# A change to a kernel

A Trainium2 kernel in Tile for eight cores. Each change is traced through the code before it is run; then its result is given, and at the end why.

## The inputs

From the reference program:

~~~python
kernel_name = 'mk_cond_resid_d2_seqx_r4_6558fc'
~~~

The reference program's inputs, by name, type and shape, before any split over the cores:

~~~text
x: bfloat16 [2, 1024, 256]
cond_256: bfloat16 [2, 64]
L0_cond_q_right: bfloat16 [4, 64]
L0_cond_spectral_gate: bfloat16 [1, 1, 1, 64]
L1_cond_Wq: bfloat16 [256, 256]
L1_cond_Wk: bfloat16 [256, 256]
L1_cond_Wv: bfloat16 [256, 256]
L1_cond_Wo: bfloat16 [256, 256]
L1_cond_g1w: bfloat16 [256, 64]
L1_cond_g1b: bfloat16 [256]
L1_cond_b1w: bfloat16 [256, 64]
L1_cond_b1b: bfloat16 [256]
L1_cond_g2w: bfloat16 [256, 64]
L1_cond_g2b: bfloat16 [256]
L1_cond_b2w: bfloat16 [256, 64]
L1_cond_b2b: bfloat16 [256]
L1_cond_gate_w: bfloat16 [1024, 256]
L1_cond_hid_w: bfloat16 [1024, 256]
L1_cond_out_w: bfloat16 [256, 1024]
~~~

## The kernel

This version passes the check below. Lines that stand in the diff are not repeated here, as marked.

~~~python
import ml_dtypes
import numpy as np
from contextlib import ExitStack
import concourse.bass as bass
from concourse import mybir
from concourse.libnrt import PhysicalAddress
from concourse.replica_groups import get_dma_mask_from_physical, logical_to_physical_core_id
BF = mybir.dt.bfloat16
F32 = mybir.dt.float32
I32 = mybir.dt.int32
ACT = mybir.ActivationFunctionType
OP = mybir.AluOpType
AX = mybir.AxisListType
ET = mybir.EngineType
D_LO, D_HI = 1e-20, 1e30
def input_shard_spec():
    own = ("core_b", "hbm")
    return {
        "x": ("core_a", own, None),
        "L1_cond_gate_w": (own, None),
        "L1_cond_hid_w": (own, None),
        "L1_cond_out_w": (None, own),
    }
C_ID, C_DG, C_EYE, C_MSK, C_SEL = 0, 128, 192, 200, 208
N_SEL = 32
C_END = C_SEL + 2 * N_SEL
def _const_table():
    ls = np.array([[0, -1, -1, -1], [1, 0, -1, 1], [1, 1, 0, -1], [1, -1, 1, 0]], np.float32)
    rx = np.zeros((4, 4, 4), np.float32)
    rx[0] = np.eye(4)
    rx[1] = [[0, -1, 0, 0], [1, 0, 0, 0], [0, 0, 0, 1], [0, 0, -1, 0]]
    rx[2] = [[0, 0, -1, 0], [0, 0, 0, -1], [1, 0, 0, 0], [0, 1, 0, 0]]
    rx[3] = [[0, 0, 0, -1], [0, 0, 1, 0], [0, -1, 0, 0], [1, 0, 0, 0]]
    rx[1:] *= -1.0
    tab = np.zeros((128, C_END), np.float32)
    tab[:, C_ID:C_ID + 128] = np.eye(128)
    eye = np.eye(4)
    for p in range(128):
        jj = p // 64
        tab[p, C_DG + p % 64] = 1.0
        for i in range(4):
            for jt in range(2):
                tab[p, C_EYE + i * 2 + jt] = eye[i, 2 * jt + jj]
        tab[p, C_MSK + p // 16] = 0.25
    for jj in range(2):
        s = tab[:, C_SEL + jj * N_SEL:]
        s[0, 0:16] = eye.reshape(16)
        s[1, 0:16] = ls.reshape(16)
        for i in range(4):
            for jt in range(2):
                s[2 + i, 16 + jt * 4:20 + jt * 4] = rx[i].T[2 * jt + jj]
        s[0, 24] = s[1, 25] = 1.0
        for i in range(4):
            s[2 + i, 28 + i] = 1.0
    return tab
def kernel(tc, ins, outs):
    nc = tc.nc
    x = ins["x"].rearrange("b t d -> (b t) d")
    out = outs[0].rearrange("b t d -> (b t) d")
    W = lambda n: ins["L1_cond_" + n]
    table = nc.inline_tensor(_const_table().astype(ml_dtypes.bfloat16), name="const_table")
    pe, a, v, g, sp = nc.tensor, nc.scalar, nc.vector, nc.gpsimd, nc.sync
    with ExitStack() as es:
        cp = es.enter_context(tc.tile_pool(name="cp", bufs=1))
        wk = es.enter_context(tc.tile_pool(name="wk", bufs=2))
        pp = es.enter_context(tc.tile_pool(name="pp", bufs=7))
        ps = es.enter_context(tc.tile_pool(name="ps", bufs=1, space=bass.MemoryType.PSUM))
        ct = lambda shape, dt, name: cp.tile(shape, dt, name=name)
        wt_ = lambda shape, dt, name: wk.tile(shape, dt, tag=name, name=name)
        ntile = [0]
        def bank(b, nb=1):
            ntile[0] += 1
# ... lines 73 to 86 stand in the diff
        gt = ct([1, 64], BF, "gt")
        tab = ct([128, C_END], BF, "tab")
        xs = ct([128, 2, 256], BF, "xs")
        gw = ct([128, 4, 2, 64], BF, "gw")
        gb = ct([128, 4, 2], BF, "gb")
        tb = ct([128, 64], BF, "tb")
        wn = {n: ct([128, 2, 256], BF, n) for n in ["Wq", "Wk", "Wv", "Wo", "gate_w", "hid_w", "out_w"]}
        qp = lambda n: W(n).rearrange("(q p) d -> p q d", p=128)
        qb = lambda n: W(n).rearrange("(q p) -> p q", p=128)
        sp.dma_start(out=tab[:], in_=table[:, :])
        a.dma_start(out=qn[0:2], in_=ins["cond_256"][:, :])
        sp.dma_start(out=qn[2:6], in_=ins["L0_cond_q_right"][:, :])
        a.dma_start(out=gt[:], in_=ins["L0_cond_spectral_gate"].rearrange("a b c d -> (a b c) d"))
        a.dma_start(out=wn["Wv"][:], in_=qp("Wv"))
        a.preload_act_table_set("natural_log_exp_and_others")
        sp.dma_start(out=xs[:], in_=x.rearrange("(q p) d -> p q d", p=128))
        for i, n in enumerate(["g1", "b1"]):
            g.dma_start(out=gw[:, i], in_=qp(n + "w"))
        for i, n in enumerate(["g1", "b1"]):
            g.dma_start(out=gb[:, i], in_=qb(n + "b"))
        bat = sp.snap(sp.partition_id() // 4)
        sp.dma_start(out=tb[:], in_=ins["cond_256"][bass.ds(bat, 1), :].partition_broadcast(128))
        sp.dma_start(out=wn["Wq"][:], in_=qp("Wq"))
        sp.dma_start(out=wn["Wk"][:], in_=qp("Wk"))
        for n in ["gate_w", "hid_w", "out_w", "Wo"]:
            sp.dma_start(out=wn[n][:], in_=qp(n))
        for i, n in ((2, "g2"), (3, "b2")):
            sp.dma_start(out=gw[:, i], in_=qp(n + "w"))
            sp.dma_start(out=gb[:, i], in_=qb(n + "b"))
        ident = tab[:, C_ID:C_ID + 128]
        jk = ct([128, 512], BF, "jk")
        VA = ct([128, 544], BF, "VA")
        VAv = VA[:].rearrange("p (k h d) -> p k h d", k=2, h=16)
        v.memset(jk[:], 0.0)
        jones = ct([128, 128], BF, "jones")
        v.memset(jones[:], 1.0)
        mean = ct([128, 128], BF, "mean")
        v.memset(mean[:], 1.0 / 256)
        mhalf = ct([128, 1], F32, "mhalf")
        v.memset(mhalf[:], -0.5)
        v.memset(VAv[:, :, :, 16:17], 1.0)
        epsn = ct([128, 1], F32, "epsn")
        epsq = ct([128, 1], F32, "epsq")
        v.memset(epsn[:], 1e-6)
        v.memset(epsq[:], 1e-8)
        def warm(k, tile, n=512):
            for _ in range(k):
                pe.matmul(tile[:, 0:n], jk[:, 0:128], jk[:, 0:n], start=True, stop=True)
        oJ = bank(7)
        warm(5, oJ)
        mf = ct([128, 8], F32, "mf")
        g.tensor_copy(mf[:], tab[:, C_MSK:C_MSK + 8])
        tq = bank(0)
        for jj in range(2):
            r = slice(64 * jj, 64 * jj + 64)
            pe.matmul(tq[r, 0:N_SEL], qn[:], tab[0:6, C_SEL + jj * N_SEL:C_SEL + (jj + 1) * N_SEL],
                      start=True, stop=True)
        tg = bank(1)
        for jj in range(2):
            r = slice(64 * jj, 64 * jj + 64)
            pe.matmul(tg[r, 0:1], gt[:], jones[0:1, 0:1], start=True, stop=True)
        qs = ct([128, N_SEL], F32, "qs")
        v.tensor_copy(qs[:], tq[:, 0:N_SEL])
        sq = ct([128, 2, 4], F32, "sq")
        q8 = qs[:, 24:32].rearrange("p (a b) -> p a b", a=2)
        v.tensor_mul(sq[:], q8, q8)
        nn = ct([128, 2], F32, "nn")
        lnn = ct([128, 2], F32, "lnn")
        lns = ct([128, 1], F32, "lns")
        rs = ct([128, 1], F32, "rs")
        prod = ct([128, 4, 2, 4], F32, "prod")
        Lb = qs[:, 0:16].rearrange("p (i o k) -> p i o k", i=4, o=1).broadcast_to([128, 4, 2, 4])
        Rb = qs[:, 16:24].rearrange("p (o j k) -> p o j k", o=1, j=2).broadcast_to([128, 4, 2, 4])
        M8 = ct([128, 8], F32, "M8")
        v.tensor_reduce(nn[:], sq[:], AX.X, OP.add)
        a.activation(lnn[:], nn[:], ACT.Ln, bias=epsq[:], accum_out=lns[:])
        a.activation(rs[:], lns[:], ACT.Exp, scale=-0.5)
        v.tensor_tensor(prod[:], Lb, Rb, OP.mult)
        v.tensor_reduce(M8[:].rearrange("p (i j) -> p i j", i=4), prod[:], AX.X, OP.add)
        v.tensor_scalar(M8[:], M8[:], tg[:, 0:1], None, OP.mult)
        M = ct([128, 4, 2], BF, "M")
        v.scalar_tensor_tensor(M[:].rearrange("p i j -> p (i j)"), M8[:], rs[:], tab[:, C_EYE:C_EYE + 8],
                               OP.mult, OP.add)
        A = ct([128, 2, 256], BF, "A")
        A2 = ct([128, 2, 256], BF, "A2")
        dg = tab[:, C_DG:C_DG + 64].rearrange("p (o c) -> p o c", o=1).broadcast_to([128, 4, 64])
        for jt in range(2):
            v.tensor_tensor(A[:, jt].rearrange("p (i c) -> p i c", i=4), dg,
                            M[:, :, jt:jt + 1].broadcast_to([128, 4, 64]), OP.mult)
        gains, gprods, bbs = [], [], []
        def gain_products(s):
            gp = ct([128, 4, 64], F32, f"gprod{s}")
            g.tensor_tensor(gp[:], gw[:, 2 * s:2 * s + 2].rearrange("p a q d -> p (a q) d"),
                            tb[:].rearrange("p (o d) -> p o d", o=1).broadcast_to([128, 4, 64]), OP.mult)
            gprods.append(gp)
        def gain_sums(s):
            gs = ct([128, 4], F32, f"gs{s}")
            v.tensor_reduce(gs[:], gprods[s][:], AX.X, OP.add)
            v.tensor_tensor(gs[:], gs[:], gb[:, 2 * s:2 * s + 2].rearrange("p a q -> p (a q)"), OP.add)
            gains.append(gs)
        gain_products(0)
        def transpose4(src, t16):
            for i in range(2):
                for q in range(2):
                    pe.transpose(t16[:, i * 256 + q * 128:i * 256 + q * 128 + 128],
                                 src[:, q, i * 128:(i + 1) * 128], ident)
        flat = lambda t: t.rearrange("p a b -> p (a b)")
        xT = ct([128, 2, 256], BF, "xT")
        wt = {n: ct([128, 2, 256], BF, n + "T") for n in ["Wq", "Wk", "Wv", "Wo"]}
        FW = ct([128, 3, 512], BF, "FW")
        warm(1, oJ)
        t = bank(2)[:].bitcast(BF)
        transpose4(xs, t)
        warm(3, oJ, 256)
        a.copy(flat(xT[:]), t[:, 0:512])
        tq16 = bank(3)[:].bitcast(BF)
        tk16 = bank(2)[:].bitcast(BF)
        KT = ct([128, 2, 256], BF, "KT")
        Qs = ct([128, 2, 2, 128], BF, "Qs")
        QP = ct([128, 2, 2, 8, 128], BF, "QP")
        xn = ct([128, 2, 256], BF, "xn")
        tsl = [slice(q * 128, (q + 1) * 128) for q in range(2)]
        x1T = [bank(4 + q)[:, 0:256] for q in range(2)]
        tv16 = bank(6)[:].bitcast(BF)
        def mean_square(dst, sqs):
            for i in range(2):
                pe.matmul(dst, mean[:], sqs[:, i * 128:(i + 1) * 128], start=i == 0, stop=i == 1)
        def ln_exp(src, eps, name):
            ln = wt_([128, 128], F32, "ln")
            inv = wt_([128, 128], F32, name)
            a.activation(ln[:], src, ACT.Ln, bias=eps)
            a.activation(inv[:], ln[:], ACT.Exp, scale=-0.5)
            return inv
        for q in range(2):
            for c in range(2):
                for i in range(2):
                    pe.matmul(x1T[q][:, c * 128:(c + 1) * 128], A[:, i, c * 128:(c + 1) * 128], xT[:, i, tsl[q]],
                              start=i == 0, stop=i == 1)
        sqs = [wt_([128, 256], BF, "sqs") for q in range(2)]
        for q in range(2):
            a.activation(sqs[q][:], x1T[q], ACT.Square)
        transpose4(wn["Wq"], tq16)
        ms = [bank(0)[:, 0:128], bank(1)[:, 0:128]]
        mean_square(ms[0], sqs[0])
        transpose4(wn["Wk"], tk16)
        mean_square(ms[1], sqs[1])
        gain_sums(0)
        v.tensor_copy(flat(wt["Wq"][:]), tq16[:, 0:512])
        bbb = ct([128, 2, 128], BF, "bbb")
        for i in range(2):
            g.tensor_scalar(bbb[:, i], jones[:], gains[0][:, 2 + i:3 + i], None, OP.mult)
        v.tensor_copy(flat(wt["Wk"][:]), tk16[:, 0:512])
        t7 = bank(7)
        inv1 = [ln_exp(ms[q], epsn[:], "inv") for q in range(2)]
        transpose4(wn["Wv"], tv16)
        warm(3, t7, 256)
        a.copy(flat(wt["Wv"][:]), tv16[:, 0:512])
        def own_xn(q, chunks=(0, 1)):
            for i in chunks:
                v.scalar_tensor_tensor(xn[:, i, tsl[q]], x1T[q][:, i * 128:(i + 1) * 128], gains[0][:, i:i + 1],
                                       inv1[q][:], OP.mult, OP.mult)
        pr = {}
        def bias_proj(nm, c, dst):
            for i in range(2):
                pe.matmul(dst, wt[nm][:, i, c * 128:(c + 1) * 128], bbb[:, i], start=i == 0, stop=False)
        def own_proj(q, nm, c, dst):
            for i in range(2):
                pe.matmul(dst, wt[nm][:, i, c * 128:(c + 1) * 128], xn[:, i, tsl[q]], start=False, stop=i == 1)
        def q_masks(lt, c, hs, eng):
            for h in hs:
                if eng is a:
                    a.activation(QP[:, lt, c, h], Qs[:, lt, c], ACT.Copy, scale=mf[:, h:h + 1])
                else:
                    eng.tensor_scalar(QP[:, lt, c, h], Qs[:, lt, c], tab[:, C_MSK + h:C_MSK + h + 1], None, OP.mult)
        def own_v(q, t):
            for i in range(2):
                pe.matmul(t[:, 0:256], bbb[:, i], wt["Wv"][:, i], start=i == 0, stop=False)
            for i in range(2):
                pe.matmul(t[:, 0:256], xn[:, i, tsl[q]], wt["Wv"][:, i], start=False, stop=i == 1)
        def own_v_out(vb):
            v.tensor_copy(VAv[:, :, :, 0:16], vb[:].rearrange("p (k h d) -> p k h d", k=2, h=16))
        def keys(slot, c, kt):
            if slot == 0:
                return KT[:, c, kt * 128:(kt + 1) * 128]
            return KR[:, slot - 1, c * 256 + kt * 128:c * 256 + kt * 128 + 128]
        def vals(slot, kt, h):
            if slot == 0:
                return VAv[:, kt, h, :]
            return VR[:, slot - 1, kt * 272 + h * 17:kt * 272 + h * 17 + 17]
# ... lines 276 to 315 stand in the diff
            transpose4(wn[nm], t16)
        def weight_out(nm):
            dst = flat(wt["Wo"][:]) if nm == "Wo" else FW[:, ("gate_w", "hid_w", "out_w").index(nm)]
            v.tensor_copy(dst, twt[nm][:, 0:512])
        def arms(engines):
            for arm in tc.SwitchCoreId(engines, n=512):
                r = arm.logical % 8
                yield arm, r, lambda d: logical_to_physical_core_id(
                    (arm.logical - r + d) % 128, arm.node_id_4, trn_type="TRN2")
        def send_to_batch(pairs, sem):
            for arm, r, phys in arms([ET.Pool]):
                for s in range(1, 4):
                    dst = phys(r // 4 * 4 + (r + s) % 4)
                    pa = PhysicalAddress.from_phys(dst, node_id=arm.node_id_4)
                    mask = get_dma_mask_from_physical(arm.pa.phys, dst)
                    for src, land_ in pairs:
                        cc.remote_dma(land_[:, 3 - s], src, remote_sem=sem, pid=pa.pnc, routing_id=pa.rid,
                                      dma_engine_mask=mask)
        OT = ct([128, 2, 256], BF, "OT")
# ... lines 335 to 453 stand in the diff
        def part(nm, i):
            for q in range(2):
                pe.transpose(twt[nm][:, i * 256 + q * 128:i * 256 + q * 128 + 128],
                             wn[nm][:, q, i * 128:(i + 1) * 128], ident)
# ... lines 458 to 474 stand in the diff
        bias_proj("Wq", 1, qc1)
        own_xn(0)
        own_proj(0, "Wk", 0, kc0)
        own_proj(0, "Wq", 0, qc0)
        own_proj(0, "Wq", 1, qc1)
        own_xn(1, (0,))
        a.copy(KT[:, 0, tsl[0]], kc0)
        v.tensor_copy(Qs[:, 0, 0], qc0)
        kc1 = bank(4)
        bias_proj("Wk", 1, kc1[:, tsl[0]])
        own_proj(0, "Wk", 1, kc1[:, tsl[0]])
        q_masks(0, 0, range(3), v)
        q_masks(0, 0, (3, 4, 5), a)
        own_xn(1, (1,))
        kr = bank(6)
        bias_proj("Wk", 0, kr[:, 0:128])
        vb = bank(2)
        for i in range(2):
            pe.matmul(vb[:, 0:256], bbb[:, i], wt["Wv"][:, i], start=i == 0, stop=False)
        scores(0)
        own_proj(1, "Wk", 0, kr[:, 0:128])
        q_masks(0, 0, (6, 7), v)
        v.tensor_copy(KT[:, 0, tsl[1]], kr[:, 0:128])
        v.tensor_copy(Qs[:, 0, 1], qc1)
        bias_proj("Wk", 1, kc1[:, tsl[1]])
        own_proj(1, "Wk", 1, kc1[:, tsl[1]])
        scores(1)
        q_masks(0, 1, range(4), v)
        q_masks(0, 1, (5, 6, 7), g)
        v.tensor_copy(KT[:, 1], kc1[:, 0:256])
        for i in range(2):
            pe.matmul(vb[:, 0:256], xn[:, i, tsl[0]], wt["Wv"][:, i], start=False, stop=i == 1)
        t7 = t7[:].bitcast(BF)
        for i in range(n):
            probs(i)
            if i + 2 < n:
                scores(i + 2)
            if i == 0:
                own_v(1, vb[:, 256:512])
                q_masks(0, 1, (4,), v)
                own_v_out(vb)
            if i == 1:
                qr = bank(5)
                for c in range(2):
                    bias_proj("Wq", c, qr[:, c * 128:(c + 1) * 128])
                    own_proj(1, "Wq", c, qr[:, c * 128:(c + 1) * 128])
                v.tensor_copy(Qs[:, 1], qr[:, 0:256].rearrange("p (c l) -> p c l", c=2))
                q_masks(1, 0, range(8), v)
                q_masks(1, 1, range(4), v)
            if i == 2:
# ... lines 525 to 531 stand in the diff
                send_to_batch(((KT[:].rearrange("p c m -> p (c m)"), KR), (VA[:], VR)), kvsem)
                q_masks(1, 1, range(4, 8), g)
                cc.wait_inc(kvsem, 6 * 16, acquire=[KR[:], VR[:]])
                gain_products(1)
                g.tensor_scalar(A2[:], A[:], 2.0, None, OP.mult)
            if i == 8:
# ... lines 538 to 602 stand in the diff
            for lt in range(2):
                O[lt] = bank(6 + lt)
                for h in range(16):
                    c, hh = h // 8, h % 8
                    S = bank(3 * (h % 2), 2)
                    for s in range(4):
                        mv = KT[:, c, :] if s == 0 else KR[:, s - 1, c * 256:c * 256 + 256]
                        pe.matmul(S[:, s * 256:(s + 1) * 256], QP[:, lt, c, hh], mv, start=True, stop=True)
                    mx = wt_([128, 1], F32, "mx")
                    v.tensor_reduce(mx[:], S[:], AX.X, OP.max)
                    v.tensor_scalar(mx[:], mx[:], -1.0, None, OP.mult)
                    P = pp.tile([128, 1536], BF, tag="P", name="P")
                    a.activation(P[:, 0:1024], S[:], ACT.Exp, bias=mx[:])
                    t16 = bank(2 + 3 * (h % 2))[:].bitcast(BF)
                    for k in range(8):
                        pe.transpose(t16[:, k * 128:(k + 1) * 128], P[:, k * 128:(k + 1) * 128], ident)
                    PT = pp.tile([128, 1536], BF, tag="P", name="PT")
                    v.tensor_copy(PT[:, 0:1024], t16)
# ... lines 621 to 627 stand in the diff
                T.h1()
                T.square_act()
# ... lines 630 to 660 stand in the diff
~~~

## The check

Each version is built for the chip and then run in the instruction-level simulator with its race detector on. The run must end, and the outputs must be finite and agree with the reference within bounds. A version can fail by a data race, a semaphore race, a deadlock, NaN or inf, wrong values, a read of memory that it has not written, or a refusal by the build. The simulator fills memory that was never written with NaN and refuses most reads of bytes that still belong to an earlier tile. Tile gives a tile its slot at its first write; tiles of one tag take their slots in the order in which the code first writes them, while other ready work may be reordered; a deadlock over slots is found when the kernel is built. The race detector takes semaphore waits and drains, with what follows from them, as order. Queue order serves between TensorE's matmuls and transposes, except in the row-tile case below; on another engine it does not order a compute instruction's write after an earlier compute instruction's read, whatever the distance. It also counts as data races, when nothing orders them, two engines on one PSUM bank and 32-partition quadrant, reads included; two matmuls from different row tiles of one tiling mode into one bank and quadrant; and two Pool instructions in which different Q7 cores both read or both write the same 16 partitions, the cores being counted from each operand's start partition. A wait on an engine's compute instruction covers its earlier compute instructions. Most reads of SBUF or PSUM bytes last written under another tensor's name are refused, padding included.

## Change 1, to the kernel above

~~~diff
--- before.py
+++ after.py
@@ -73,14 +73,14 @@
             return ps.tile([128, 512 * nb], F32, name=f"ps{ntile[0]}", offset=b * 2048)
         landA = ct([128, 8, 256], BF, "landA")
         landB = ct([128, 8, 258], BF, "landB")
-        landR = ct([128, 8, 256], BF, "landR")
+        landR = ct([128, 8, 512], BF, "landR")
         v.memset(landB[:, :, 256:257], 1.0)
         KR = ct([128, 3, 512], BF, "KR")
         VR = ct([128, 3, 544], BF, "VR")
         FR = ct([128, 3, 1536], BF, "FR")
         cc = es.enter_context(tc.collective(replica_groups=[list(range(8))],
-                                            shared_outs=[landA[:], landB[:], landR[:], KR[:], VR[:], FR[:]], sems=5))
-        kvsem, fsem, semA, semB, semR = cc.sems
+                                            shared_outs=[landA[:], landB[:], landR[:], KR[:], VR[:], FR[:]], sems=6))
+        kvsem, fsem, semA, semB, semC, semR = cc.sems
         main = tc.manual_schedule(engines={ET.PE, ET.Activation, ET.DVE, ET.Pool, ET.SP})
         main.__enter__()
         qn = ct([6, 64], BF, "qn")
@@ -276,40 +276,72 @@
         def fw(n, s):
             j = ("gate_w", "hid_w", "out_w").index(n)
             return (FW[:, j] if s == 0 else FR[:, s - 1, j * 512:(j + 1) * 512]).rearrange("p (i m) -> p i m", i=2)
-        own = [[(0, kt, 0, 0, hf) for kt in range(2) for hf in range(2)] +
-               [(0, kt, 0, 1, hf) for hf in range(2) for kt in range(2)],
-               [(0, kt, 1, c, hf) for c in range(2) for hf in range(2) for kt in range(2)]]
-        rem = [[(s, kt, lt, c, hf) for s in range(1, 4) for kt in range(2) for c in range(2) for hf in range(2)]
-               for lt in range(2)]
-        units = own[0] + own[1] + rem[0] + rem[1]
-        sizes = [1, 1, 2, 2, 2] + [2, 3, 3] + [3] * 8 + [3] * 7 + [2, 1]
+        ownA = [(0, kt, 0, hf) for kt in range(2) for hf in range(2)] + [(0, kt, 1, hf) for hf in range(2) for kt in range(2)]
+        remA = [(s, kt, c, hf) for s in range(1, 4) for kt in range(2) for c in range(2) for hf in range(2)]
         tiles, k = [], 0
-        for w in sizes:
-            tiles.append(units[k:k + w])
+        for w in [1, 1, 2, 2, 2]:
+            tiles.append(ownA[k:k + w])
             k += w
+        pair0 = len(tiles)
+        tiles += [[(0, kt, sub, 0, 8)] for sub in range(2) for kt in range(2)]
+        tiles += [remA[k:k + 3] for k in range(0, 24, 3)]
+        iA = len(tiles) - 1
+        rem = [(s, kt) for s in range(1, 4) for kt in range(2)]
+        tiles += [[(s, kt, 0, 0, 8)] for s, kt in rem]
+        iB = len(tiles) - 1
+        tiles += [[(s, kt, 1, 0, 8)] for s, kt in rem[:-1]] + [[rem[-1] + (1, h, 4)] for h in (0, 4)]
         n = len(tiles)
-        St, Pt, O, ndone = {}, {}, {}, {0: 0, 1: 0}
-        tile_of = {u: (i, j) for i, us in enumerate(tiles) for j, u in enumerate(us)}
+        St, Pt, O = {}, {}, {}
+        ndone, nall = {"A": 0, "B": 0, "C": 0}, {"A": 128, "B": 64, "C": 64}
+        def paired(i):
+            return len(tiles[i][0]) == 5
+        def width(i):
+            return 128 * tiles[i][0][4] if paired(i) else 512 * len(tiles[i])
         def scores(i):
-            S = St[i] = bank(3 * (i % 2), len(tiles[i]))
-            for j, (s, kt, lt, c, hf) in enumerate(tiles[i]):
+            S = St[i] = bank(3 * (i % 2), (width(i) + 511) // 512)
+            if paired(i):
+                (s, kt, sub, h0, nh), = tiles[i]
+                for c in range(2):
+                    pe.matmul(S[:, c * nh * 64:(c + 1) * nh * 64].rearrange("p (h l) -> p h l", h=nh), keys(s, c, kt),
+                              QP[:, 1, c, h0:h0 + nh, sub * 64:sub * 64 + 64], start=True, stop=True)
+                return
+            for j, (s, kt, c, hf) in enumerate(tiles[i]):
                 pe.matmul(S[:, j * 512:(j + 1) * 512], keys(s, c, kt),
-                          QP[:, lt, c, hf * 4:hf * 4 + 4].rearrange("p h l -> p (h l)"), start=True, stop=True)
+                          QP[:, 0, c, hf * 4:hf * 4 + 4].rearrange("p h l -> p (h l)"), start=True, stop=True)
         def probs(i):
-            w = len(tiles[i]) * 512
-            P = Pt[i] = pp.tile([128, 1536], BF, tag="P", name="P")
-            a.activation(P[:, 0:w], St.pop(i)[:, 0:w], ACT.Exp)
-        def weighted(us):
-            for u in us:
-                s, kt, lt, c, hf = u
-                i, j = tile_of[u]
-                if lt not in O:
-                    O[lt] = bank(6 + lt)
+            if paired(i) and tiles[i][0][0] == 0:
+                P = ct([128, 1024], BF, f"P{i}")
+            else:
+                P = pp.tile([128, 1536], BF, tag="P", name="P")
+            Pt[i] = P
+            src, dst = St.pop(i)[:, 0:width(i)], P[:, 0:width(i)]
+            if paired(i):
+                src = src.rearrange("p (c h l) -> p c h l", c=2, l=64)
+                dst = dst.rearrange("p (h c l) -> p c h l", c=2, l=64)
+            a.activation(dst, src, ACT.Exp)
+        def weighted(i):
+            key = "BC"[tiles[i][0][2]] if paired(i) else "A"
+            if key not in O:
+                O[key] = bank({"A": 6, "B": 7, "C": 2}[key])
+            if paired(i):
+                (s, kt, sub, h0, nh), = tiles[i]
+                P = Pt[i][:, 0:nh * 128].rearrange("p (h m) -> p h m", h=nh)
+                if s == 0:
+                    V = VAv[:, kt]
+                else:
+                    V = VR[:, s - 1, kt * 272:(kt + 1) * 272].rearrange("p (h d) -> p h d", h=16)
+                V = V.rearrange("p (c h) d -> p h c d", c=2)
+                for h in range(h0, h0 + nh):
+                    pe.matmul(O[key][:, h * 34:(h + 1) * 34].rearrange("p (c d) -> p c d", c=2), P[:, h - h0], V[:, h],
+                              start=ndone[key] == 0, stop=ndone[key] == nall[key] - 1)
+                    ndone[key] += 1
+                return
+            for j, (s, kt, c, hf) in enumerate(tiles[i]):
                 for hh in range(4):
                     h = c * 8 + hf * 4 + hh
-                    pe.matmul(O[lt][:, h * 17:(h + 1) * 17], Pt[i][:, j * 512 + hh * 128:j * 512 + hh * 128 + 128],
-                              vals(s, kt, h), start=ndone[lt] == 0, stop=ndone[lt] == 127)
-                    ndone[lt] += 1
+                    pe.matmul(O["A"][:, h * 17:(h + 1) * 17], Pt[i][:, j * 512 + hh * 128:j * 512 + hh * 128 + 128],
+                              vals(s, kt, h), start=ndone["A"] == 0, stop=ndone["A"] == 127)
+                    ndone["A"] += 1
         twt = {}
         def weight_tr(nm, t16):
             twt[nm] = t16
@@ -335,119 +367,139 @@
         xn2 = ct([128, 2, 256], BF, "xn2")
         act = ct([128, 8, 256], BF, "act")
         resA, resB = landA[:, 0], landB[:, 0]
-        okt = ct([128, 2, 16], BF, "okt")
+        okt = ct([128, 32], BF, "okt")
         k4 = lambda t: t.rearrange("p (k l) -> p k l", k=4)
         class Tail:
-            def __init__(self, lt):
-                self.lt = lt
-                self.ls = slice(lt * 128, (lt + 1) * 128)
+            def __init__(self, key, q0, w, dst, rows, ok0):
+                self.key, self.w, self.dst, self.rows, self.ok0 = key, w, dst, rows, ok0
+                self.ls = slice(q0, q0 + w)
                 self.hv, self.e = {}, {}
             def norm(self):
-                Ov = self.Ov = O[self.lt][:, 0:272].rearrange("p (h d) -> p h d", h=16)
-                rec = wt_([128, 16, 1], F32, "rec")
-                v.reciprocal(rec[:], Ov[:, :, 16:17])
-                On = self.On = wt_([128, 256], BF, "On")
-                v.tensor_tensor(On[:].rearrange("p (h d) -> p h d", h=16), Ov[:, :, 0:16],
-                                rec[:].broadcast_to([128, 16, 16]), OP.mult)
+                nh = self.nh = 16 if self.w == 128 else 8
+                Ov = O[self.key][:, 0:272].rearrange("p (h d) -> p h d", h=nh)
+                self.den = Ov[:, :, 16:17]
+                rec = wt_([128, 16, 1], F32, "rec")[:, 0:nh]
+                v.reciprocal(rec, self.den)
+                On = self.On = wt_([128, 256], BF, "On")[:, 0:nh * 16]
+                Onv = On.rearrange("p (h d) -> p h d", h=nh)
+                if self.w == 128:
+                    v.tensor_tensor(Onv, Ov[:, :, 0:16], rec.broadcast_to([128, 16, 16]), OP.mult)
+                    return
+                for c in range(2):
+                    r = slice(c * 64, c * 64 + 64)
+                    v.tensor_tensor(Onv[r], Ov[r, :, c * 17:c * 17 + 16], rec[r].broadcast_to([64, 8, 16]), OP.mult)
             def check(self):
-                ok = wt_([128, 16, 1], F32, "ok")
-                v.tensor_scalar(ok[:], self.Ov[:, :, 16:17], D_LO, None, OP.is_ge)
-                v.scalar_tensor_tensor(okt[:, self.lt].rearrange("p (h o) -> p h o", o=1),
-                                       self.Ov[:, :, 16:17], D_HI, ok[:], OP.is_le, OP.mult)
+                ok = wt_([128, 16, 1], F32, "ok")[:, 0:self.nh]
+                v.tensor_scalar(ok, self.den, D_LO, None, OP.is_ge)
+                v.scalar_tensor_tensor(okt[:, self.ok0:self.ok0 + self.nh].rearrange("p (h o) -> p h o", o=1),
+                                       self.den, D_HI, ok, OP.is_le, OP.mult)
             def tr(self, b):
+                w = self.w
                 t16 = bank(b)[:].bitcast(BF)
-                for i in range(2):
+                for i in range(w // 64):
                     pe.transpose(t16[:, i * 128:(i + 1) * 128], self.On[:, i * 128:(i + 1) * 128], ident)
-                v.tensor_copy(OT[:, :, self.ls], t16[:, 0:256].rearrange("p (i l) -> p i l", i=2))
+                v.tensor_copy(OT[:, :, self.ls], t16[:, 0:2 * w].rearrange("p (i l) -> p i l", i=2))
             def h0(self, b):
-                self.h = bank(b)[:, 0:256]
+                w = self.w
+                self.h = bank(b)[:, 0:2 * w]
                 for c in range(2):
                     for i in range(2):
-                        pe.matmul(self.h[:, c * 128:(c + 1) * 128], A[:, i, c * 128:(c + 1) * 128],
+                        pe.matmul(self.h[:, c * w:(c + 1) * w], A[:, i, c * 128:(c + 1) * 128],
                                   xT[:, i, self.ls], start=c == 0 and i == 0, stop=False)
             def h1(self):
+                w = self.w
                 for c in range(2):
                     for i in range(2):
-                        pe.matmul(self.h[:, c * 128:(c + 1) * 128], wt["Wo"][:, i, c * 128:(c + 1) * 128],
+                        pe.matmul(self.h[:, c * w:(c + 1) * w], wt["Wo"][:, i, c * 128:(c + 1) * 128],
                                   OT[:, i, self.ls], start=False, stop=c == 1 and i == 1)
             def square_act(self):
-                self.sq = wt_([128, 256], BF, "sqs")
-                a.activation(self.sq[:], self.h, ACT.Square)
-                hs = wt_([128, 256], F32, "hs")
-                a.copy(hs[:], self.h)
-                self.h = hs[:]
+                self.sq = wt_([128, 256], BF, "sqs")[:, 0:2 * self.w]
+                a.activation(self.sq, self.h, ACT.Square)
+                hs = wt_([128, 256], F32, "hs")[:, 0:2 * self.w]
+                a.copy(hs, self.h)
+                self.h = hs
             def square_dve(self):
-                hs = wt_([128, 256], F32, "hs")
-                v.tensor_copy(hs[:], self.h)
-                self.h = hs[:]
-                self.sq = wt_([128, 256], BF, "sqs")
-                v.tensor_tensor(self.sq[:], hs[:], hs[:], OP.mult)
+                hs = wt_([128, 256], F32, "hs")[:, 0:2 * self.w]
+                v.tensor_copy(hs, self.h)
+                self.h = hs
+                self.sq = wt_([128, 256], BF, "sqs")[:, 0:2 * self.w]
+                v.tensor_tensor(self.sq, hs, hs, OP.mult)
             def rms_pool(self, b):
+                w = self.w
                 t = bank(b)
                 for i in range(2):
-                    pe.matmul(t[:, 0:1], self.sq[:, i * 128:(i + 1) * 128], mean[:, 0:1], start=i == 0, stop=i == 1)
-                ss = wt_([128, 1], F32, "ss")
-                self.inv1 = wt_([128, 1], F32, "inv1")
-                v.tensor_scalar(ss[:], t[:, 0:1], 1e-6, None, OP.add)
-                g.tensor_tensor(self.inv1[:], ss[:], mhalf[:], OP.pow)
+                    pe.matmul(t[0:w, 0:1], self.sq[:, i * w:(i + 1) * w], mean[:, 0:1], start=i == 0, stop=i == 1)
+                ss = wt_([128, 1], F32, "ss")[0:w]
+                self.inv1 = wt_([128, 1], F32, "inv1")[0:w]
+                v.tensor_scalar(ss, t[0:w, 0:1], 1e-6, None, OP.add)
+                g.tensor_tensor(self.inv1, ss, mhalf[0:w], OP.pow)
             def spread(self, b):
-                dgi = wt_([128, 128], BF, "dgi")
-                v.tensor_scalar(dgi[:], ident, self.inv1[:], None, OP.mult)
-                self.inv = bank(b)[:, 0:128]
-                pe.matmul(self.inv, jones[:], dgi[:], start=True, stop=True)
-            def xn(self):
-                us = [wt_([128, 128], F32, f"u{i}") for i in range(2)]
+                w = self.w
+                dgi = wt_([128, 128], BF, "dgi")[0:w, 0:w]
+                v.tensor_scalar(dgi, ident[0:w, 0:w], self.inv1, None, OP.mult)
+                self.inv = bank(b)[:, 0:w]
+                pe.matmul(self.inv, jones[0:w, :], dgi, start=True, stop=True)
+            def xn(self, with_act=False):
+                w = self.w
+                us = [wt_([128, 128], F32, f"u{i}")[:, 0:w] for i in range(2)]
                 for i in range(2):
-                    v.scalar_tensor_tensor(us[i][:], self.h[:, i * 128:(i + 1) * 128], gains[1][:, i:i + 1], self.inv,
+                    v.scalar_tensor_tensor(us[i], self.h[:, i * w:(i + 1) * w], gains[1][:, i:i + 1], self.inv,
                                            OP.mult, OP.mult)
-                if self.lt == 0:
-                    v.tensor_scalar(xn2[:, 0, self.ls], us[0][:], gains[1][:, 2:3], None, OP.add)
+                if with_act:
+                    a.activation(xn2[:, 0, self.ls], us[0], ACT.Identity, bias=gains[1][:, 2:3])
                 else:
-                    a.activation(xn2[:, 0, self.ls], us[0][:], ACT.Identity, bias=gains[1][:, 2:3])
-                v.tensor_scalar(xn2[:, 1, self.ls], us[1][:], gains[1][:, 3:4], None, OP.add)
-            def proj(self, nm, hf, b, ks=range(4)):
-                if 0 in ks:
-                    self.hv[nm, hf] = bank(b)
-                t = self.hv[nm, hf]
+                    v.tensor_scalar(xn2[:, 0, self.ls], us[0], gains[1][:, 2:3], None, OP.add)
+                v.tensor_scalar(xn2[:, 1, self.ls], us[1], gains[1][:, 3:4], None, OP.add)
+            def proj(self, nm, part, b, ks=None):
+                w, ks = self.w, part if ks is None else ks
+                if ks[0] == part[0]:
+                    self.hv[nm, part[0]] = bank(b)
+                t = self.hv[nm, part[0]]
                 for k in ks:
-                    w = fw(nm, hf * 2 + k // 2)
+                    wk_ = fw(nm, k // 2)
+                    o = (k - part[0]) * w
                     for i in range(2):
-                        pe.matmul(t[:, k * 128:(k + 1) * 128], w[:, i, (k % 2) * 128:(k % 2) * 128 + 128],
+                        pe.matmul(t[:, o:o + w], wk_[:, i, (k % 2) * 128:(k % 2) * 128 + 128],
                                   xn2[:, i, self.ls], start=i == 0, stop=i == 1)
-            def keep(self, nm, hf):
-                k = ct([128, 512], F32, f"{nm}{hf}")
-                v.tensor_copy(k[:], self.hv[nm, hf][:])
-                self.hv[nm, hf] = k
-            def silu(self, hf):
-                self.e[hf] = wt_([128, 512], F32, "e")
-                a.activation(self.e[hf][:], self.hv["gate_w", hf][:], ACT.Silu)
-            def silu_out(self, hf, parts=1):
-                w = 4 // parts
-                for k in range(0, 4, w):
-                    v.tensor_tensor(act[:, hf * 4 + k:hf * 4 + k + w, self.ls], k4(self.e[hf][:])[:, k:k + w],
-                                    k4(self.hv["hid_w", hf][:])[:, k:k + w], OP.mult)
+            def keep(self, nm, part):
+                k = ct([128, 512], F32, f"{nm}{self.key}{part[0]}")
+                v.tensor_copy(k[:], self.hv[nm, part[0]][:])
+                self.hv[nm, part[0]] = k
+            def silu(self, part):
+                e = self.e[part[0]] = wt_([128, 512], F32, f"e{self.key}")
+                m = len(part) * self.w
+                a.activation(e[:, 0:m], self.hv["gate_w", part[0]][:, 0:m], ACT.Silu)
+            def silu_out(self, part, pieces=1):
+                w, m = self.w, len(part) // pieces
+                for k in range(0, len(part), m):
+                    cols = slice(k * w, (k + m) * w)
+                    v.tensor_tensor(act[:, part[k]:part[k] + m, self.ls],
+                                    self.e[part[0]][:, cols].rearrange("p (k l) -> p k l", k=m),
+                                    self.hv["hid_w", part[0]][:, cols].rearrange("p (k l) -> p k l", k=m), OP.mult)
             def y0(self, b):
-                self.y = bank(b)
+                self.y = bank(b)[self.rows, 0:256]
                 for i in range(2):
-                    pe.matmul(self.y[:, 0:256], xT[:, i, self.ls], A2[:, i], start=i == 0, stop=False)
-                    pe.matmul(self.y[:, 0:256], OT[:, i, self.ls], wt["Wo"][:, i], start=False, stop=False)
-            def y1(self, hf):
-                for k in range(hf * 4, hf * 4 + 4):
-                    pe.matmul(self.y[:, 0:256], act[:, k, self.ls], fw("out_w", k // 2)[:, k % 2],
-                              start=False, stop=k == 7)
+                    pe.matmul(self.y, xT[:, i, self.ls], A2[:, i], start=i == 0, stop=False)
+                    pe.matmul(self.y, OT[:, i, self.ls], wt["Wo"][:, i], start=False, stop=False)
+            def y1(self, part):
+                for k in part:
+                    pe.matmul(self.y, act[:, k, self.ls], fw("out_w", k // 2)[:, k % 2], start=False, stop=k == 7)
             def out(self, eng):
-                dst = (resA, resB[:, 0:256])[self.lt]
                 if eng is a:
-                    a.copy(dst, self.y[:, 0:256])
+                    a.copy(self.dst, self.y)
                 else:
-                    v.tensor_copy(dst, self.y[:, 0:256])
-        TA, TB = Tail(0), Tail(1)
+                    v.tensor_copy(self.dst, self.y)
+        H0, H1, ALL = range(4), range(4, 8), range(8)
+        lo, hi, full = slice(0, 64), slice(64, 128), slice(0, 128)
+        TA = Tail("A", 0, 128, resA, full, 0)
+        TB = Tail("B", 128, 64, resB[lo, 0:256], lo, 16)
+        TC = Tail("C", 192, 64, resB[hi, 0:256], hi, 24)
         slots = {i: [] for i in range(n)}
         def at(i, *fs):
             slots[i] += fs
-        iA = max(tile_of[u][0] for u in rem[0])
-        late = own[1]
-        lag = {0: [], 1: tiles[0], 2: tiles[1] + tiles[2]}
+        todo = {i: [i] for i in range(n)}
+        todo.update({0: [], 1: [0], 2: [1, 2], 5: [], 6: [], 7: [], 8: [], 9: [9], 10: [5, 10], 11: [6, 11],
+                     iA + 2: [iA + 2, 7], iA + 3: [iA + 3, 8]})
         def late_weights():
             t = bank(7)[:].bitcast(BF)
             twt["out_w"], twt["Wo"] = t[:, 0:512], t[:, 512:1024]
@@ -458,17 +510,17 @@
         at(5, lambda: weight_out("gate_w"), lambda: weight_out("hid_w"), late_weights, lambda: part("out_w", 0))
         at(6, lambda: part("out_w", 1), lambda: part("Wo", 0))
         at(7, lambda: part("Wo", 1), lambda: weight_out("out_w"), lambda: weight_out("Wo"), lambda: gain_sums(1))
-        for j in range(4):
-            at(8 + j, lambda j=j: weighted(late[2 * j:2 * j + 2]))
         at(iA, TA.norm, TA.check)
         at(iA + 1, lambda: TA.tr(6))
         at(iA + 2, lambda: TA.h0(6), TA.h1, TA.square_dve)
         at(iA + 3, lambda: TA.rms_pool(6))
-        at(iA + 4, lambda: TA.spread(6), TA.xn)
-        at(iA + 5, lambda: TA.proj("gate_w", 0, 6, (0, 1)))
-        at(iA + 6, lambda: TA.proj("gate_w", 0, 6, (2, 3)), lambda: TA.keep("gate_w", 0))
-        at(iA + 7, lambda: TA.proj("hid_w", 0, 6, (0, 1)))
-        at(iA + 8, lambda: TA.proj("hid_w", 0, 6, (2, 3)))
+        at(iA + 5, lambda: TA.spread(6), TA.xn)
+        at(iB, TB.norm, TB.check)
+        at(iB + 1, lambda: TA.proj("gate_w", H0, 6))
+        at(iB + 2, lambda: TA.keep("gate_w", H0), lambda: TB.tr(5))
+        at(iB + 3, lambda: TB.h0(7), TB.h1, TB.square_dve)
+        at(iB + 4, lambda: TA.proj("hid_w", H0, 6), lambda: TB.rms_pool(5))
+        at(iB + 6, lambda: TB.spread(5), TB.xn)
         qc0, kc0, qc1 = bank(0)[:, 0:128], bank(2)[:, 0:128], bank(1)[:, 0:128]
         bias_proj("Wk", 0, kc0)
         bias_proj("Wq", 0, qc0)
@@ -525,7 +577,8 @@
                 weight_tr("gate_w", t7[:, 0:512])
             if i == 3:
                 weight_tr("hid_w", t7[:, 512:1024])
-            weighted(lag.get(i, tiles[i] if i not in (5, 6, 7) else []))
+            for j in todo[i]:
+                weighted(j)
             for f in slots[i]:
                 f()
             if i == 1:
@@ -538,65 +591,70 @@
                 send_to_batch(((FW[:].rearrange("p j m -> p (j m)"), FR),), fsem)
                 cc.wait_inc(fsem, 3 * 16, acquire=[FR[:]])
         a.preload_act_table_set("silu_and_others")
-        TB.norm()
-        TB.h0(0)
-        TA.proj("gate_w", 1, 1)
-        TA.proj("hid_w", 1, 2, (0, 1))
-        TB.check()
-        TB.tr(3)
-        TA.silu(0)
-        TA.silu(1)
-        TA.proj("hid_w", 1, 2, (2, 3))
-        TB.h1()
-        TB.square_act()
-        TA.silu_out(0)
-        TA.silu_out(1)
-        TA.y0(5)
-        TB.rms_pool(4)
-        TB.y0(7)
-        TA.y1(0)
-        t6 = bank(6)
-        TB.spread(4)
-        TB.xn()
-        TA.y1(1)
-        warm(1, t6)
+        TC.norm()
+        TC.h0(0)
+        TA.proj("gate_w", H1, 1)
+        TB.proj("gate_w", ALL, 4)
+        TC.check()
+        TC.tr(3)
+        TA.silu(H0)
+        TB.silu(ALL)
+        TC.h1()
+        TC.square_act()
+        TA.silu(H1)
+        TB.proj("hid_w", ALL, 5)
+        TA.silu_out(H0)
+        TC.rms_pool(3)
+        TA.proj("hid_w", H1, 7)
+        TB.silu_out(range(8), 2)
+        TA.silu_out(H1)
+        TA.y0(2)
+        TB.y0(4)
+        TC.y0(6)
+        TA.y1(H0)
+        TC.spread(3)
+        TC.xn(True)
+        TA.y1(H1)
         TA.out(a)
-        tcnt = bank(6)
-        pe.matmul(tcnt[:, 0:32], jones[:], okt[:].rearrange("p a h -> p (a h)"), start=True, stop=True)
+        TB.y1(ALL)
+        TB.out(a)
+        tcnt = bank(3)
+        pe.matmul(tcnt[:, 0:32], jones[:], okt[:], start=True, stop=True)
         cnt = ct([128, 1], F32, "cnt")
         cnti = ct([1, 1], I32, "cnti")
-        TB.proj("gate_w", 0, 3)
-        TB.proj("hid_w", 0, 0)
-        TB.silu(0)
+        TC.proj("gate_w", H0, 0)
+        TC.proj("hid_w", H0, 5)
+        TC.silu(H0)
         v.tensor_reduce(cnt[:], tcnt[:, 0:32], AX.X, OP.add)
         v.tensor_copy(cnti[:], cnt[0:1])
-        v.tensor_scalar(resB[:, 256:258], cnt[:].broadcast_to([128, 2]), 4095.5, None, OP.is_ge)
-        TB.proj("gate_w", 1, 1)
-        TB.silu(1)
-        TB.proj("hid_w", 1, 2)
-        TB.silu_out(0)
-        TB.y1(0)
-        TB.silu_out(1, 2)
-        TB.y1(1)
-        TB.out(a)
-        def send_to_root(land_, src, sem, arm, r, phys):
+        v.tensor_scalar(resB[hi, 256:258], cnt[hi].broadcast_to([64, 2]), 4095.5, None, OP.is_ge)
+        TC.proj("gate_w", H1, 1)
+        TC.silu(H1)
+        TC.proj("hid_w", H1, 7)
+        TC.silu_out(H0)
+        TC.y1(H0)
+        TC.silu_out(H1)
+        TC.y1(H1)
+        TC.out(a)
+        def send_to_root(dst, src, sem, arm, r, phys):
             root = phys(0)
             pa = PhysicalAddress.from_phys(root, node_id=arm.node_id_4)
-            cc.remote_dma(land_[:, r], src, remote_sem=sem, pid=pa.pnc, routing_id=pa.rid,
+            cc.remote_dma(dst, src, remote_sem=sem, pid=pa.pnc, routing_id=pa.rid,
                           dma_engine_mask=get_dma_mask_from_physical(arm.pa.phys, root))
-        def root_wait(land_, sem, phys):
+        def root_wait(dst, sem, phys, times=1):
             nrecv = sum(get_dma_mask_from_physical(phys(s), phys(0)).bit_count() for s in range(1, 8))
-            cc.wait_inc(sem, nrecv, acquire=[land_[:, 1:8]])
-        halves = out.rearrange("(r q p) d -> q p r d", p=128, q=2)
-        def store(q, land_):
-            sp.dma_start(out=halves[q], in_=land_[:, :, 0:256])
+            cc.wait_inc(sem, nrecv * times, acquire=[dst])
+        orows = out.rearrange("(r t) d -> t r d", t=256)
         for arm, r, phys in arms([ET.Pool, ET.SP]):
             if r == 0:
                 cc.wait_entry_barrier(synchronizes=[landA[:]])
-                root_wait(landA, semA, phys)
-                store(0, landA)
+                root_wait(landA[:, 1:8], semA, phys)
+                sp.dma_start(out=orows[0:128], in_=landA[:])
+                root_wait(landB[lo, 1:8], semB, phys)
+                sp.dma_start(out=orows[128:192], in_=landB[lo, :, 0:256])
             else:
-                send_to_root(landA, resA, semA, arm, r, phys)
+                send_to_root(landA[:, r], resA, semA, arm, r, phys)
+                send_to_root(landB[lo, r, 0:256], resB[lo, 0:256], semB, arm, r, phys)
         main.__exit__(None, None, None)
         good = nc.values_load(cnti[0:1, 0:1], min_val=0, max_val=4096)
         with tc.If(good < 4096):
@@ -621,7 +679,7 @@
                     for k in range(8):
                         pe.matmul(O[lt][:, h * 17:(h + 1) * 17], PT[:, k * 128:(k + 1) * 128], vals(k // 2, k % 2, h),
                                   start=(h == 0 and k == 0), stop=(h == 15 and k == 7))
-                T = Tail(lt)
+                T = Tail(lt, lt * 128, 128, (resA, resB[:, 0:256])[lt], full, 0)
                 T.norm()
                 T.tr(3)
                 T.h0(4)
@@ -630,31 +688,33 @@
                 T.rms_pool(5)
                 T.spread(5)
                 T.xn()
-                for hf in range(2):
+                for hf in (H0, H1):
                     T.proj("gate_w", hf, 0)
                     T.proj("hid_w", hf, 1)
                     T.silu(hf)
                     T.silu_out(hf)
                 T.y0(2)
-                T.y1(0)
-                T.y1(1)
+                T.y1(ALL)
                 T.out(a)
         for arm, r, phys in arms([ET.Pool, ET.SP]):
             if r == 0:
                 cc.wait_entry_barrier(synchronizes=[landB[:]])
-                root_wait(landB, semB, phys)
-                store(1, landB)
-                root_wait(landR, semR, phys)
+                root_wait(landB[hi, 1:8], semC, phys)
+                sp.dma_start(out=orows[192:256], in_=landB[hi, :, 0:256])
+                root_wait(landR[:, 1:8], semR, phys, 2)
             else:
-                send_to_root(landB, resB, semB, arm, r, phys)
-                send_to_root(landR, resA, semR, arm, r, phys)
-        allok = ct([1, 1], F32, "allok")
-        alloki = ct([1, 1], I32, "alloki")
-        v.tensor_reduce(allok[:], landB[0:1, :, 256], AX.X, OP.min)
-        v.tensor_copy(alloki[:], allok[:])
-        fine = nc.values_load(alloki[0:1, 0:1], engines=[ET.SP], min_val=0, max_val=1)
+                send_to_root(landB[hi, r], resB[hi], semC, arm, r, phys)
+                send_to_root(landR[:, r, 0:256], resA, semR, arm, r, phys)
+                send_to_root(landR[:, r, 256:512], resB[:, 0:256], semR, arm, r, phys)
+        allok = ct([128, 1], F32, "allok")
+        alloki = ct([128, 1], I32, "alloki")
+        v.tensor_reduce(allok[hi], landB[hi, :, 256], AX.X, OP.min)
+        v.tensor_copy(alloki[hi], allok[hi])
+        fine = nc.values_load(alloki[64:65, 0:1], engines=[ET.SP], min_val=0, max_val=1)
         with tc.If(fine < 1):
             for arm, r, phys in arms([ET.SP]):
                 if r == 0:
-                    sp.dma_start(out=halves[0][:, 0], in_=resA)
-                    sp.dma_start(out=halves[0][:, 1:8], in_=landR[:, 1:8])
+                    sp.dma_start(out=orows[0:128, 0], in_=resA)
+                    sp.dma_start(out=orows[0:128, 1:8], in_=landR[:, 1:8, 0:256])
+                    sp.dma_start(out=orows[128:256, 0], in_=resB[:, 0:256])
+                    sp.dma_start(out=orows[128:256, 1:8], in_=landR[:, 1:8, 256:512])
~~~

### Trace

1. Hunks in order.
 - Hunk 1: landR grows to [128,8,512] and sems goes from 5 to 6 (semC added).
 - Hunk 2: units are rebuilt. Query half 0 stays as "A"; half 1 splits into 64-query groups "B" and "C" holding two heads per stationary block. Own-pair P tiles move to `ct`. O banks become 6, 7, 2.
 - Hunk 3: Tail takes width, rows and dst; okt becomes [128,32]; tags become `e{key}`.
 - Hunk 5: the loop uses todo.
 - Hunk 6: epilogue for TA/TB/TC, and sends split over semA/semB.
 - Hunks 7 and 8: fallback Tail arguments, semC, two sends on semR, flag on partitions 64–127.

2. Tile list. ownA gives tiles 0–4 (widths 1,1,2,2,2). Pairs: 5,6 are sub 0 and 7,8 are sub 1. remA gives 9–16, so iA=16. Sub 0 remote is 17–22, so iB=22. Sub 1 remote is 23–27, then halves 28 and 29; n=30. Matmul counts: A is 8·4+24·4=128. B is 2·8+6·8=64. C is 16+5·8+4+4=64. All equal `nall`, so each `stop` falls on the last matmul. The last slot, iB+6=28, lies inside the loop.

3. Do scores read masks before they are written? `scores(5)` is issued at i=3 and reads `QP[:, 1, c, 0:8, 0:64]` for both c. The masks for c=0 and c=1 heads 0–3 are written at i=1 by v, and heads 4–7 by g in the `if i == 1:` block, ahead of `cc.wait_inc(kvsem...`. All precede i=3 in the text, so Tile orders the read. The Pool part does not wait for peers' data. It closes.

4. Score layout. nh=8: each c writes 512 fp32, exactly one bank, `bank(.,2)`. Tiles 28/29: nh=4, two 256-column products share one bank, each with start=True. The second clears bits, not data, as the Trainium skill's PSUM page says, and nothing accumulates there. `probs` views src as (c h l), with h=8 or 4, and writes dst as (h c l); every column of `0:width` is written.

5. Is the paired product right? The stationary P[:, h-h0] is 128 keys by (c,l); the moving V[:, h] is [128,2,17], giving 34 columns at h*34, total 272. Row block c needs columns c*17..c*17+15, which `Ov[r, :, c*17:c*17+16]` takes. The denominator is always read at column 16, head h of c=0. Every head's 17th V column is 1.0, so that is the row sum of P for either c. Correct. The transpose of On [128,128] gives partition (h,d), columns (c,l). The copy to `OT[:, :, ls]` as "p (i l)" puts c on i, matching channel c*128+h*16+d.

6. PSUM banks.
 - Bank 2 for O["C"] starts at i=18 by todo `[18, 7]`. The last three-bank even tile is 16, read by probs(16) earlier. Tiles 18–28 even use banks 0,1 only.
 - Bank 7 for O["B"] starts at i=10. late_weights' bank 7 is evacuated at slot 7. norm and check read it at 22, and `TB.h0(7)` comes at 25.
 - Bank 5: the last three-bank odd tile is 15. TB.tr at 24, rms at 26, spread and xn at 28, TB hid_w after the loop.
 - Bank 6: O["A"] is complete at 16 and read there. tr 17, h0 18, rms 19, spread/xn 21, gate 23, keep 24, hid 26, read by `TA.silu_out(H0)` before `TC.y0(6)`.
 No live value is overwritten.

7. Epilogue banks. TC.h0(0) is copied to hs before TC gate uses bank 0. TB gate in bank 4 is read by TB.silu before `TB.y0(4)`. O["C"] in bank 2 is read by norm and check before `TA.y0(2)`. Bank 3 goes tr, rms, spread, xn, then tcnt. TA hid H1 in bank 7 is consumed by `TA.silu_out(H1)` before TC hid H1. TC.proj H0 writes 256 columns and silu reads `0:m`, m=256, so no unwritten PSUM is read. keep reads 512, which 4·128 wrote.

8. Row and column tiles. TB.y is on partitions 0–63, TC.y on 64–127, in different banks, with K=128. `spread` uses K=64 with `jones[0:w, :]`, always at row 0. No second row tile of that mode appears in the bank, so the row-tile hazard does not arise. The Pool pow uses operands all starting at partition 0.

9. Pools. wk has two buffers. hs: TA 18–21, TB 25–28, TC later; the third waits on TA's last read, already issued. eA takes two, eB one, eC two, all within bufs. Tag P tiles are consumed by `weighted` soon after probs; the long-lived tiles 5–8 are outside the pool in `ct`, so lag cannot exhaust seven slots. Growth is 4 KiB for landR, 8 KiB for P5–P8 and 16 KiB for the e tags. The large visible items (P 21, lands and received buffers 32, QP 8, weights about 20, wk about 30 KiB, and the rest) stay well short of 208 KiB.

10. Flag. okt columns 0:16, 16:24, 24:32 over 128 partitions give 4096, matching `good < 4096`. `resB[hi, 256:258]` is written before `send_to_root(landB[hi, r], resB[hi]...`. Column 257 is written for hi, and lo sends only 0:256, so neither send reads unwritten bytes. On non-roots `landB[hi, :, 256]` is the memset one plus the own flag.

11. Semaphores. semA, semB and semC each take one send per peer and one wait of nrecv. semR takes two sends and the wait has `times=2`. No intermediate threshold exists that a different increment could meet.

12. Is landB[lo] written remotely without an entry barrier naming it? The first arm names only landA. The root's earlier local accesses to landB are `v.memset(landB[:, :, 256:257], 1.0)` and slot 0. The remote lo writes cover slots 1–7, columns 0:256, so bytes are disjoint. The store follows `root_wait(landB[lo, 1:8]`, which acquires them. What `synchronizes` adds beyond this is not on the printed lines; some risk stays. Hi sends do cover column 256.

13. Stores. orows[0:128], [128:192], [192:256] are [t,8,256], matching each source; together they cover 256 rows per core. The fallback rewrites resA and resB after their first sends, tracked as writes after reads. The later stores over the same rows are tracked too. alloki is read at partition 64, which `v.tensor_copy(alloki[hi], allok[hi])` wrote.

14. Weighing. No certain fault was found. The riskiest new access is the remote write into landB[lo] ahead of the landB barrier; its byte range, columns 0:256 of slots 1–7, misses the memset and slot 0, and the semB wait acquires it before the store. Second is bank 2 for O["C"], closed by the two-bank width of tiles after 16. The forecast is a pass, with remaining doubt over the barrier.

Verdict before the run: it passes the check (chance of passing: 72 in 100).

### Result

The version passed the check.

## Why change 1 passed

A near version failed with a data race:

~~~text
concourse.bass_interp.WorkerRaceCondition: Worker process crashed during simulation: 2 (exit code 1), 3 (exit code 1)
[cut]
~~~

From that version to this one:

~~~diff
--- before.py
+++ after.py
@@ -397,10 +397,6 @@
                 w = self.w
                 t16 = bank(b)[:].bitcast(BF)
-                for i in range(2):
-                    if w == 128:
-                        pe.transpose(t16[:, i * 128:(i + 1) * 128], self.On[:, i * 128:(i + 1) * 128], ident)
-                    else:
-                        r = slice(i * 64, i * 64 + 64)
-                        pe.transpose(t16[:, r], self.On[r, 0:128], ident[r, r])
+                for i in range(w // 64):
+                    pe.transpose(t16[:, i * 128:(i + 1) * 128], self.On[:, i * 128:(i + 1) * 128], ident)
                 v.tensor_copy(OT[:, :, self.ls], t16[:, 0:2 * w].rearrange("p (i l) -> p i l", i=2))
             def h0(self, b):
~~~

The place where this could most easily break is `tr` for the 64-query tails. `On` for B and C holds two 64-row blocks (c, l) of 128 columns. The passing code moves them with one transpose: `for i in range(w // 64)` gives one trip at w=64, over all 128 partitions of `On`, so K=128 and a single row position. Its output already has the layout that the copy to `OT` expects, columns (c, l).

The near version instead ran two transposes, `pe.transpose(t16[:, r], self.On[r, 0:128], ident[r, r])`, with `r` starting at partition 0 and then 64. These are two row tiles of one tiling mode, and both write all 128 output partitions of one bank, in different columns. The check's text counts that as a data race. It says queue order serves between TensorE instructions except across row tiles, and the Trainium skill's PSUM page says software must order them.

The message is cut and names no pair. Only the 64-query branch of `tr` differs, and only `TB.tr(5)` and `TC.tr(3)` take it, so the race lies in one or both of them. The other row-limited matmul of the tails, `pe.matmul(self.inv, jones[0:w, :], dgi`, stays at row 0. The PSUM page reports the collision error and wrong sums for such writes; the near version on a chip is not run.

The trace in hindsight. The forecast was right, but the deciding line was met only in passing. Step 5 used "The transpose of On [128,128]" for layout and did not ask about row tiles. Step 8 asked that question and answered it for `spread` and the y outputs, not for `tr`. Recounted: 30 tiles, iA=16, iB=22, 128/64/64 matmuls, and 16 KiB net growth for the e tags (five tags with the fallback's two, against one before). Step 12 left open what `synchronizes` adds for landB[lo]; the pass shows only that the simulator found no fault there. Step 9's total rests on rounded sums.

To carry over. When an attention block is split so that two 64-row groups share one tile, check every transpose or matmul that slices its K partitions: two row starts of one tiling mode writing one PSUM bank and quadrant need ordering that the TensorE queue does not give, while one full 128-row instruction avoids it.
